# A change to a kernel

A Trainium2 kernel in raw Bass. Each change is traced through the code before it is run; then its result is given, and at the end why.

## The inputs

From the reference program:

~~~python
kernel_name = 'mk_prb_d2_jaxref_r8_d96c57'
~~~

The reference program's inputs, by name, type and shape:

~~~text
L0_attn_x: float32 [4, 1024, 128]
L0_attn_W_qkv: float32 [128, 384]
L0_attn_W_o: float32 [128, 128]
L0_ffn_wqkv: float32 [2, 128, 1536]
L0_ffn_q_scale: float32 [2, 64]
L0_ffn_k_scale: float32 [2, 64]
L0_ffn_wo: float32 [2, 512, 128]
L0_ffn_ln_g: float32 [2, 128]
L0_ffn_ln_b: float32 [2, 128]
L0_ffn_w1: float32 [2, 128, 682]
L0_ffn_b1: float32 [2, 682]
L0_ffn_w2: float32 [2, 341, 128]
L0_ffn_b2: float32 [2, 128]
L1_attn_Wq: float32 [128, 128]
L1_attn_Wk: float32 [128, 128]
L1_attn_Wv: float32 [128, 128]
L1_attn_Wo: float32 [128, 128]
L1_ffn_gate_w: float32 [8, 128]
L1_ffn_gate_b: float32 [8]
L1_ffn_w1: float32 [8, 128, 512]
L1_ffn_b1: float32 [8, 512]
L1_ffn_w2: float32 [8, 512, 128]
L1_ffn_b2: float32 [8, 128]
~~~

## The kernel

This version passes the check below. Parts that the changes do not touch are left out, as marked.

~~~python
import math
from contextlib import ExitStack
import numpy as np
import concourse.bass as bass
from concourse import mybir
F32 = mybir.dt.float32
BF16 = mybir.dt.bfloat16
U32 = mybir.dt.uint32
ALU = mybir.AluOpType
ACT = mybir.ActivationFunctionType
AX = mybir.AxisListType
B, T, D = 4, 1024, 128
NT = T // 128
# ... lines 14 to 16 left out
DEPTH, LH, LD = 2, 8, 64
INNER = LH * LD
WIN = 64
HID = int(D * 4 * 2 / 3)
# ... lines 21 to 26 left out
def constant_arrays():
    c = {}
    c["ident"] = np.eye(128, dtype=np.float32)
# ... lines 30 to 33 left out
    q = p % WIN
    allowed = (q <= j - 0) & (j <= q + WIN)
    window = np.where(allowed, 0.0, -BIG)
    first = np.where(allowed & ~((p < WIN) & (j < WIN)), 0.0, -BIG)
# ... lines 38 to 43 left out
    d = np.arange(D) % DH
    c["rope"] = np.stack([cos.T[d % half], sin.T[d % half] * np.where(d < half, -1.0, 1.0)[:, None]], axis=1).astype(np.float32)
    idx = np.arange(0, LD, 2, dtype=np.float32)
    inv = (np.float32(1.0) / np.float32(10000.0) ** (idx / np.float32(LD))).astype(np.float32)
# ... lines 48 to 50 left out
    base = ((idx + np.float32(0.4 * LD)) / np.float32(1.4 * LD)).astype(np.float32)
    power = ((t - T // 2) / np.float32(WIN // 2)).astype(np.float32)
    sc = base[None, :].astype(np.float64) ** power[:, None].astype(np.float64)
    sc = np.concatenate([sc, sc], -1)
    sign = np.where(np.arange(LD) < LD // 2, -1.0, 1.0)[None, :]
    tabs = np.stack([np.cos(fr) * sc * 8.0, np.sin(fr) * sc * sign * 8.0,
                     np.cos(fr) / sc, np.sin(fr) / sc * sign], axis=0)
    c["xpos"] = tabs.reshape(4, NT, 128, LD).transpose(2, 0, 1, 3).astype(np.float32).copy()
    return c
def build(nc, a, c, out):
    ctx = ExitStack()
    with ctx:
        taken = {}
        def sb(name, shape, dt=F32, where=ctx):
            taken[name] = taken.get(name, 0) + 1
            return where.enter_context(nc.sbuf_tensor(name if taken[name] == 1 else f"{name}_{taken[name]}", shape, dt))
        sems = {}
        def S(name):
            if name not in sems:
                sems[name] = ctx.enter_context(nc.semaphore(name))
            return sems[name]
        PS = ctx.enter_context(nc.psum_tensor("PS", [128, 8, 512], F32))
        parts_dram = nc.dram_tensor("parts_dram", (2, 128, 3, T), BF16, kind="Internal").ap()
        max_dram = nc.dram_tensor("max_dram", (HG, 3, GH * NT, 128), BF16, kind="Internal").ap()
        w_attn0 = sb("w_attn0", [128, 5, D])
        w_out0 = sb("w_out0", [128, D])
        w_attn1 = sb("w_attn1", [128, 5, D])
        w_out1 = sb("w_out1", [128, D])
        w_qkv = sb("w_qkv", [128, DEPTH, 3 * INNER])
        w_o = sb("w_o", [128, DEPTH, 4, D])
        w_up = sb("w_up", [128, DEPTH, 2 * HID])
        w_down = sb("w_down", [128, DEPTH, 3, D])
        b_up = sb("b_up", [128, DEPTH, 2, 3])
        b_down = sb("b_down", [128, DEPTH, D])
# ... lines 85 to 88 left out
        b_e2 = sb("b_e2", [NT * E, NT, D])
        ident = sb("ident", [128, 128])
# ... lines 91 to 96 left out
        xpos = sb("xpos", [128, DEPTH, 4, NT, LD])
        minus_half = sb("minus_half", [128, 2 * LH])
        tie = sb("tie", [128, E, E])
        x_tok = sb("x_tok", [128, NT, D])
        xs_tok = sb("xs_tok", [128, NT, D])
# ... lines 102 to 110 left out
        def end_phase():
            nc.all_engine_barrier()
            for s in sems.values():
                nc.gpsimd.sem_clear(s)
            nc.all_engine_barrier()
        with ExitStack() as tmp:
            windowf = sb("windowf", [128, 2, 128], F32, tmp)
            causalf = sb("causalf", [128, 2, 128], F32, tmp)
            xposf = sb("xposf", [128, 4, NT, LD], F32, tmp)
            scales = sb("scales", [128, DEPTH, 4, LD], F32, tmp)
            loads = [
                (w_attn0[:], a["w_attn0"]), (w_out0[:], a["w_out0"]), (w_attn1[:], a["w_attn1"]), (w_out1[:], a["w_out1"]),
                (w_qkv[:], a["w_qkv"]), (w_o[:], a["w_o"]), (w_up[:], a["w_up"]),
# ... lines 124 to 127 left out
                (ident[:], c["ident"]), (causalf[:], c["causal"]), (keep[:], c["keep"]), (windowf[:], c["window"]),
# ... lines 129 to 131 left out
            with nc.Block() as block:
# ... lines 133 to 146 left out
                def _(dve):
                    dve.wait_ge(S("weights_in"), 16 * len(loads))
                    dve.tensor_copy(identb[:], ident[:])
# ... lines 150 to 152 left out
                    for l in range(DEPTH):
                        for k in range(4):
                            dve.tensor_tensor(xpos[:, l, k], xposf[:, k], scales[:, l, k].unsqueeze(1).to_broadcast([128, NT, LD]), ALU.mult)
        end_phase()
        def layer_norm(block, x, dst, ready, tag, before_pow=None):
            @block.vector
            def _(dve):
# ... lines 160 to 167 left out
                dve.tensor_scalar(var_eps[:], mean_var[:, :, 1], 1e-5, None, ALU.add).then_inc(S(tag + "_var"), 1)
                dve.wait_ge(S(tag + "_rstd"), 1)
                for i in range(NT):
                    dve.tensor_scalar(dst[:, i, :], x[:, i, :], mean_var[:, i, 0:1], rstd[:, i:i + 1],
                                      ALU.subtract, ALU.mult).then_inc(S(tag + "_normed"), 1)
# ... lines 173 to 182 left out
        def shifted_evac(eng, copy, bank, half, sem):
            t0 = 512 * half
            copy(hT[0:64, t0:t0 + 512], PS[0:64, bank, :])
            n = 512 if half == 0 else 511
            return copy(hT[64:128, t0 + 1:t0 + 1 + n], PS[64:128, bank, 0:n])
        def act_copy(act):
            return lambda o, i: act.activation(o, i, ACT.Copy)
        def projections(block, w, xT, phi, Vst, r_q, r_k, scr, parts, Qs, Ks):
            @block.tensor
            def _(pe):
# ... lines 193 to 200 left out
                if phi:
                    pe.wait_ge(S("rotated"), 2)
                    pe.wait_ge(S("v_out"), 1)
                    for i in range(NT):
                        last = pe.transpose(PS[:, i // 4, 128 * (i % 4):128 * (i % 4) + 128], r_k[:, 128 * i:128 * i + 128], ident[:])
                    last.then_inc(S("k_turned"), 1)
            @block.vector
            def _(dve):
                link = chain(dve, S("proj_dve"))
                for n, r in enumerate((r_q, r_k)):
# ... lines 211 to 215 left out
                    if phi:
                        link(dve.tensor_tensor(r[:], scr[:, 0], scr[:, 1], ALU.add))
                        dve.tensor_scalar(scr[:, 0], r[:], 0.0, None, ALU.min).then_inc(S("phi_in"), 1)
                        dve.wait_ge(S("phi_out"), n + 1)
                        dve.scalar_tensor_tensor(r[:], r[:], 0.0, scr[:, 1], ALU.max, ALU.add).then_inc(S("rotated"), 1)
                    else:
                        dve.tensor_tensor(r[:], scr[:, 0], scr[:, 1], ALU.add).then_inc(S("rotated"), 1)
                    dve.wait_ge(S("rotated"), n + 1)
                    link(dve.tensor_copy(parts[:, n, 0], r[:]))
                    link(dve.tensor_tensor(scr[:, 0], r[:], parts[:, n, 0], ALU.subtract))
                    link(dve.tensor_copy(parts[:, n, 1], scr[:, 0]))
                    link(dve.tensor_tensor(scr[:, 1], scr[:, 0], parts[:, n, 1], ALU.subtract))
# ... lines 228 to 230 left out
            def _(act):
                if phi:
                    for n in range(2):
                        act.wait_ge(S("phi_in"), n + 1)
                        act.activation(scr[:, 1], scr[:, 0], ACT.Exp).then_inc(S("phi_out"), 1)
                act.wait_ge(S("proj_v"), 1)
                for j in range(2):
                    last = act.activation(Vst[:, 4 * j:4 * j + 4, :, 0:DH],
                                          PS[:, j, :].rearrange("p (i h d) -> p i h d", i=4, h=H), ACT.Copy)
# ... lines 240 to 260 left out
        def out_projection(pe_wait, block, y_tok, yT, w, dst, tag):
            @block.tensor
            def _(pe):
                pe_wait(pe)
                for i in range(NT):
                    last = pe.transpose(PS[:, i // 4, 128 * (i % 4):128 * (i % 4) + 128], y_tok[:, i, :], ident[:])
# ... lines 267 to 272 left out
            def _(act):
                act.wait_ge(S(tag + "_turned"), 1)
                for j in range(2):
                    act.activation(yT[:, 512 * j:512 * j + 512], PS[:, j, :], ACT.Copy).then_inc(S(tag + "_yT"), 1)
            @block.vector
            def _(dve):
                dve.wait_ge(S(tag + "_out"), 1)
                for j in range(2):
                    dve.tensor_tensor(dst[:, 4 * j:4 * j + 4, :], x_tok[:, 4 * j:4 * j + 4, :],
                                      PS[:, 2 + j, :].rearrange("p (i d) -> p i d", i=4), ALU.add)
        x_dram = a["x"].rearrange("b (i p) d -> b p i d", p=128)
        out_dram = out.rearrange("b (i p) d -> b p i d", p=128)
        with nc.Fori(0, B) as b:
            with nc.Block() as block:
# ... lines 287 to 289 left out
                layer_norm(block, x_tok, xs_tok, lambda dve: dve.wait_ge(S("x_in"), 16), "ln0")
                @block.tensor
                def _(pe):
                    for i in range(NT):
                        pe.wait_ge(S("ln0_normed"), i + 1)
                        last = pe.transpose(PS[:, i // 4, 128 * (i % 4):128 * (i % 4) + 128], xs_tok[:, i, :], ident[:])
# ... lines 296 to 298 left out
                def _(act):
                    for j in range(2):
                        act.wait_ge(S("xT_bank"), j + 1)
                        act.activation(xT[:, 512 * j:512 * j + 512], PS[:, j, :], ACT.Copy)
            end_phase()
            with ExitStack() as tmp:
                Vst = sb("Vst", [128, NT, H, SLOT], F32, tmp)
                y_tok = sb("y_tok", [128, NT, D], F32, tmp)
# ... lines 307 to 334 left out
                for m in range(N_UNITS + LEAD + 12):
# ... lines 336 to 343 left out
                    if GH <= n and n % GH == 0 and n // GH <= N_UNITS // GH:
                        order.append(("values", n // GH - 1))
# ... lines 346 to 349 left out
                with nc.Block() as block:
                    @block.tensor
                    def _(pe):
# ... lines 353 to 379 left out
                        def values(v):
                            g, k = divmod(v, len(blocks2))
                            i, lo, hi = blocks2[k]
                            pe.wait_ge(S("exp"), GH * (v + 1))
                            if k == 0 and g:
                                pe.wait_ge(S("O_copied"), g)
                            bank = lo // 512
                            for h in range(GH):
                                last = pe.matmul(PS[SLOT * h:SLOT * h + SLOT, 5 + bank, lo - 512 * bank:hi - 512 * bank],
                                                 Vst[:, i, GH * g + h, :], P[:, (GH * v + h) % NP, 0:hi - lo],
                                                 start=(i == 0), stop=(i == (3, NT - 1)[bank]))
                            last.then_inc(S("values"), 1)
                        def turn_max(g):
# ... lines 393 to 397 left out
                            pe.transpose(PS[0:GH * NT, 7, 0:128], mx[:, g % 2, :, :, 0], ident[:]).then_inc(S("m_turned"), 1)
                        def turn_out(g, j):
# ... lines 400 to 403 left out
                            for k in range(4):
                                i = 4 * j + k
                                last = pe.transpose(PS[:, 7, 128 * k:128 * k + 128], O[:, 128 * i:128 * i + 128], ident[:])
                            last.then_inc(S("O_turned"), 1)
                        for step, k in order:
                            if step == "max":
                                max_scores(k)
                            elif step == "key":
                                key_scores(k)
                            elif step == "values":
                                values(k)
                            elif step == "turn_max":
# ... lines 416 to 419 left out
                    def _(dve):
# ... lines 421 to 431 left out
                        def split(g):
# ... lines 433 to 438 left out
                            link(dve.tensor_tensor(mT2[:], mT[:], m_parts[:, 0], ALU.subtract))
                            link(dve.tensor_copy(m_parts[:, 1], mT2[:]))
                            link(dve.tensor_tensor(mT[:], mT2[:], m_parts[:, 1], ALU.subtract))
                            dve.tensor_copy(m_parts[:, 2], mT[:]).then_inc(S("m_parts"), 1)
                            dve.wait_ge(S("m_parts"), g + 1)
                        def normalise(g, j):
# ... lines 445 to 447 left out
                            dve.tensor_tensor(y_tok[:, 4 * j:4 * j + 4, 32 * g:32 * g + 32].rearrange("p i (h d) -> p i h d", h=GH),
                                              o[:, :, :, 0:DH], den[:].unsqueeze(3).to_broadcast([128, 4, GH, DH]), ALU.mult).then_inc(S("y"), 1)
                            dve.wait_ge(S("y"), 2 * g + j + 1)
                        for step, k in order:
# ... lines 452 to 455 left out
                            elif step == "turn_max":
                                split(k)
                            elif step == "turn_out":
                                normalise(*k)
                    @block.scalar
                    def _(act):
                        def copy_out(act, g):
                            act.wait_ge(S("values"), (g + 1) * len(blocks2))
                            if g:
                                act.wait_ge(S("O_turned"), 2 * g)
                            act.activation(O[:], PS[:, 5:7, :].rearrange("p a b -> p (a b)"), ACT.Copy).then_inc(S("O_copied"), 1)
                        for n in range(N_UNITS):
                            g, u = divmod(n, U)
                            i, lo, hi = blocks2[u // GH]
                            if u == 2 and g:
                                copy_out(act, g - 1)
                            act.wait_ge(S("key_scores"), n + 1)
                            if n >= NP:
                                act.wait_ge(S("values"), (n - NP) // GH + 1)
                            act.activation(P[:, n % NP, 0:hi - lo], PS[:, 3 + n % 2, 0:hi - lo], ACT.Exp,
                                           scale=1.0 / math.sqrt(DH)).then_inc(S("exp"), 1)
                        copy_out(act, HG - 1)
                    @block.gpsimd
                    def _(pool):
                        pool.memset(zero_rows[:], 0.0).then_inc(S("zero_rows"), 1)
                    @block.sync
                    def _(sp):
                        def stack(g):
                            if g >= 3:
                                sp.wait_ge(S("key_scores"), (g - 2) * U)
                            sp.dma_start(Qs[M_ROW:M_ROW + 3, g % 3], zero_rows[:]).then_inc(S(f"q_in{g}"), 16)
                            for k in range(6):
                                restack(sp, Qs[:, g % 3], 0, k, GH * g, GH, 0, T, S(f"q_in{g}"))
                                restack(sp, Ks[:, g % 3], 1, k, GH * g, GH, 0, T, S(f"k_in{g}"))
                        sp.wait_ge(S("zero_rows"), 1)
                        for g in range(3):
                            stack(g)
                        for g in range(HG):
                            sp.wait_ge(S("m_parts"), g + 1)
                            sp.dma_start(max_dram[g].rearrange("j r t -> r j t"), m_parts[:]).then_inc(S("m_out"), 16)
                            sp.wait_ge(S("m_out"), 16 * (g + 1))
                            sp.dma_start(Qs[M_ROW:M_ROW + 3, g % 3], max_dram[g].rearrange("j (h i) t -> j h (i t)", h=GH)).then_inc(S("m_in"), 16)
                            if g == 1:
                                stack(3)
                end_phase()
                with nc.Block() as block:
                    out_projection(lambda pe: None, block, y_tok, yT, w_out0, x_tok, "o0")
                end_phase()
            for l in range(DEPTH):
                with ExitStack() as tmp:
                    NV = 4
                    raw = sb("raw", [128, 2, 3, INNER], F32, tmp)
                    sq = sb("sq", [128, 2, INNER], F32, tmp)
                    ra = sb("ra", [128, 2, INNER], F32, tmp)
                    rb = sb("rb", [128, 2, INNER], F32, tmp)
                    ss = sb("ss", [128, 2, LH], F32, tmp)
                    nrm = sb("nrm", [128, 2, LH], F32, tmp)
                    qk = sb("qk", [128, 2, INNER], F32, tmp)
                    qT = sb("qT", [128, 2, 4, 128], F32, tmp)
# ... lines 515 to 529 stand in the diff
                        def _(pe):
                            for i in range(NT):
                                pe.transpose(PS[:, i // 4, 128 * (i % 4):128 * (i % 4) + 128], xs_tok[:, i, :], ident[:]).then_inc(S("h_turned"), 1)
                            def project(i):
                                if i == 0:
                                    pe.wait_ge(S("set"), 1)
                                    pe.wait_ge(S("hT"), 2)
                                else:
                                    pe.wait_ge(S("raw"), i)
                                for n in range(3):
                                    if n == 2 and i >= 4:
# ... lines 541 to 579 stand in the diff
                                        for g in range(2):
                                            last = pe.matmul(PS[64 * w:64 * w + 64, 5 + g, 128 * k:128 * k + 128],
                                                             qT[LD * g:LD * g + LD, i % 2, k, 64 * w:64 * w + 64],
                                                             kT[LD * g:LD * g + LD, k, 128 * i + 64 * w:128 * i + 64 * w + 128],
# ... lines 584 to 622 stand in the diff
                                act.wait_ge(S("h_turned"), 4 * (j + 1))
                                shifted_evac(act, act_copy(act), j, j, None).then_inc(S("hT"), 1)
                            def raw_qkv(i):
                                act.wait_ge(S("qkv"), i + 1)
                                if i >= 2:
                                    act.wait_ge(S("rot"), 2 * (i - 1))
# ... lines 629 to 661 stand in the diff
                            dve.memset(kT[:, :, 0:WIN], 0.0)
                            dve.memset(V_B[0:64, 0, :, 0:LD], 0.0)
                            dve.memset(hT[64:128, 0:1], 0.0)
                            for V in (V_A, V_B):
                                last = dve.memset(V[:, :, :, LD:LD + 1], 1.0)
                            last.then_inc(S("set"), 1)
                            def rotate(i):
                                dve.wait_ge(S("sq"), i + 1)
                                dve.reduce_sum(ss[:], sq[:].rearrange("p n (h d) -> p n h d", h=LH), AX.X).then_inc(S("ss"), 1)
                                if i:
                                    dve.wait_ge(S("qk"), i)
                                for n in range(2):
                                    x = raw[:, i % 2, n].rearrange("p (h a d) -> p h a d", h=LH, a=2)
                                    cos = xpos[:, l, 2 * n, i].unsqueeze(1).to_broadcast([128, LH, LD])
                                    sin = xpos[:, l, 2 * n + 1, i].rearrange("p (a d) -> p a d", a=2).unsqueeze(1).to_broadcast([128, LH, 2, LD // 2])
                                    dve.tensor_tensor(ra[:, n].rearrange("p (h d) -> p h d", h=LH), raw[:, i % 2, n].rearrange("p (h d) -> p h d", h=LH), cos, ALU.mult)
                                    dve.tensor_tensor(rb[:, n].rearrange("p (h a d) -> p h a d", h=LH, a=2), x[:, :, ::-1, :], sin, ALU.mult).then_inc(S("rot"), 1)
                                dve.wait_ge(S("rot"), 2 * (i + 1))
# ... lines 680 to 703 stand in the diff
                                last.then_inc(S("o"), 1)
# ... lines 705 to 719 stand in the diff
                                pool.wait_ge(S("ss"), i + 1)
                                if i:
                                    pool.wait_ge(S("qk"), i)
                                pool.tensor_scalar(nrm[:], ss[:], 1e-24, None, ALU.max).then_inc(S("norm2"), 1)
                                pool.wait_ge(S("norm2"), i + 1)
                                pool.tensor_tensor(nrm[:].rearrange("p n h -> p (n h)"), nrm[:].rearrange("p n h -> p (n h)"), minus_half[:, 0:2 * LH], ALU.pow).then_inc(S("nrm"), 1)
                        @block.sync
                        def _(sp):
                            sp.wait_ge(S("set"), 1)
                            for i in range(NT):
                                sp.wait_ge(S("raw"), i + 1)
                                v = raw[:, i % 2, 2].rearrange("p (h d) -> p h d", h=LH)
                                if i >= NV:
                                    sp.wait_ge(S("pv"), 2 * (i - NV + 1))
                                sp.dma_start(V_A[:, i % NV, :, 0:LD], v).then_inc(S(f"v_in{i % NV}"), 16)
                                sp.dma_start(V_B[64:128, i % NV, :, 0:LD], v[0:64]).then_inc(S(f"v_in{i % NV}"), 16)
                                if i + 1 < NT:
                                    if i + 1 >= NV:
                                        sp.wait_ge(S("pv"), 2 * (i + 2 - NV))
                                    sp.dma_start(V_B[0:64, (i + 1) % NV, :, 0:LD], v[64:128]).then_inc(S(f"v_low{(i + 1) % NV}"), 16)
                    end_phase()
                with ExitStack() as tmp:
                    hs = sb("hs", [128, NT, D], F32, tmp)
                    hn = sb("hn", [128, T], F32, tmp)
                    gl = sb("gl", [128, 2, 512], F32, tmp)
                    hid = sb("hid", [128, 3, T], F32, tmp)
                    with nc.Block() as block:
                        @block.sync
                        def _(sp):
                            sp.dma_start(hs[1:128, :, 64:], xs_tok[0:127, :, 64:]).then_inc(S("shift"), 16)
                            sp.dma_start(hs[0:1, 1:, 64:], xs_tok[127:128, 0:NT - 1, 64:]).then_inc(S("shift"), 16)
                        def first_token(pool):
                            pool.memset(hs[0:1, 0, 64:], 0.0).then_inc(S("first"), 1)
                        def ready(dve):
                            link = chain(dve, S("hs_dve"))
                            link(dve.tensor_copy(hs[:, :, 0:64], xs_tok[:, :, 0:64]))
                            dve.wait_ge(S("first"), 1)
                            dve.wait_ge(S("shift"), 32)
                        layer_norm(block, hs, hs, ready, "lnf", first_token)
                        @block.tensor
                        def _(pe):
                            for i in range(NT):
                                pe.wait_ge(S("lnf_normed"), i + 1)
                                last = pe.transpose(PS[:, i // 4, 128 * (i % 4):128 * (i % 4) + 128], hs[:, i, :], ident[:])
                                if i % 4 == 3:
                                    last.then_inc(S("hn_turned"), 1)
                            def up(n):
# ... lines 767 to 794 left out
                        def _(dve):
                            for j in range(2):
                                dve.wait_ge(S("hn_turned"), j + 1)
                                dve.tensor_scalar(hn[:, 512 * j:512 * j + 512], PS[:, j, :], ln_gb[:, l, 0:1], ln_gb[:, l, 1:2], ALU.mult, ALU.add).then_inc(S("hn"), 1)
                            dve.tensor_tensor(xs_tok[:], xs_tok[:], b_down[:, l].unsqueeze(1).to_broadcast([128, NT, D]), ALU.add).then_inc(S("xb"), 1)
                            for n in range(6):
                                j, cw = n // 3, HID_CHUNKS[n % 3][1]
                                dve.wait_ge(S("gelu"), n + 1)
                                dve.scalar_tensor_tensor(hid[0:cw, n % 3, 512 * j:512 * j + 512], PS[0:cw, 2 + 2 * (n % 2), :], b_up[0:cw, l, 0, n % 3:n % 3 + 1],
                                                         gl[0:cw, n % 2, :], ALU.add, ALU.mult).then_inc(S("hid"), 1)
                            dve.wait_ge(S("xb"), 1)
                            for j in range(2):
                                dve.wait_ge(S("down"), j + 1)
                                dve.tensor_tensor(xs_tok[:, 4 * j:4 * j + 4, :], xs_tok[:, 4 * j:4 * j + 4, :], PS[:, 6 + j, :].rearrange("p (i d) -> p i d", i=4), ALU.add)
                    end_phase()
            with nc.Block() as block:
                def both(dve):
                    link = chain(dve, S("both"))
                    link(dve.tensor_tensor(x_tok[:], x_tok[:], xs_tok[:], ALU.add))
                layer_norm(block, x_tok, xs_tok, both, "ln1")
                @block.tensor
                def _(pe):
                    for i in range(NT):
                        pe.wait_ge(S("ln1_normed"), i + 1)
                        last = pe.transpose(PS[:, i // 4, 128 * (i % 4):128 * (i % 4) + 128], xs_tok[:, i, :], ident[:])
# ... lines 820 to 822 left out
                def _(act):
                    for j in range(2):
                        act.wait_ge(S("xT_bank"), j + 1)
                        act.activation(xT[:, 512 * j:512 * j + 512], PS[:, j, :], ACT.Copy)
            end_phase()
            with ExitStack() as second:
                w_e1 = sb("w_e1", [128, E, EH], F32, second)
                w_e2 = sb("w_e2", [128, E, 4, D], F32, second)
                with ExitStack() as tmp:
# ... lines 832 to 834 left out
                    y_tok = sb("y_tok1", [128, NT, D], F32, tmp)
# ... lines 836 to 844 left out
                    k_tok = sb("k_tok", [128, NT, D], F32, tmp)
# ... lines 846 to 850 left out
                    with nc.Block() as block:
                        @block.tensor
                        def _(pe):
# ... lines 854 to 884 left out
                            def turn_out(i):
# ... lines 886 to 888 left out
                                for g in range(HG):
                                    last = pe.transpose(PS[:, 7, 128 * g:128 * g + 128], O[:, g, :], ident[:])
# ... lines 891 to 903 left out
                        def _(dve):
# ... lines 905 to 908 left out
                            def normalise(i):
# ... lines 910 to 913 left out
                                dve.tensor_tensor(y_tok[:, i, :].rearrange("p (g h d) -> p g h d", g=HG, h=GH), o[:, :, :, 0:DH],
                                                  den[:].unsqueeze(3).to_broadcast([128, HG, GH, DH]), ALU.mult).then_inc(S("y"), 1)
                            for i in range(NT):
                                for g in range(HG):
# ... lines 918 to 921 left out
                                    dve.tensor_tensor(A[:, n % 4], PS[:, 2 + n % 2, :].rearrange("p (k t) -> p k t", k=GH),
                                                      keep[:].unsqueeze(1).to_broadcast([128, GH, 128]), ALU.mult).then_inc(S("kept"), 1)
                                if i + 1 < NT:
# ... lines 925 to 927 left out
                                    dve.tensor_tensor(KV[:, (i + 1) % 2], PS[:, 6, :].rearrange("p (h s) -> p h s", h=H),
                                                      head_of[:].unsqueeze(2).to_broadcast([128, H, SLOT]), ALU.mult).then_inc(S("state"), 1)
# ... lines 930 to 933 left out
                        def _(act):
                            for i in range(NT):
# ... lines 936 to 938 left out
                                act.activation(O[:].rearrange("p g t -> p (g t)"), PS[:, 4 + i % 2, :], ACT.Copy).then_inc(S("O_copied"), 1)
# ... lines 940 to 954 left out
                with ExitStack() as tmp:
# ... lines 956 to 963 left out
                    with nc.Block() as block:
                        jobs = [(e, j) for e in range(E) for j in range(2)]
                        @block.tensor
                        def _(pe):
# ... lines 968 to 986 left out
                            for n in range(len(jobs)):
                                if n + 1 < len(jobs):
                                    up(n + 1)
                                if n == 0:
                                    pe.wait_ge(S("gw"), 1)
                                    pe.transpose(PS[0:NT * E, 7, 0:128], gw[:].rearrange("p i e -> p (i e)"), ident[:]).then_inc(S("gw_turned"), 1)
# ... lines 993 to 998 left out
                        def _(act):
                            act.wait_ge(S("gate_less"), 1)
                            act.activation(gate[:], gate[:], ACT.Exp).then_inc(S("gate_exp"), 1)
# ... lines 1002 to 1008 left out
                        def _(dve):
# ... lines 1010 to 1012 left out
                            link(dve.tensor_tensor(gate[:], PS[:, 7, 0:NT * E].rearrange("p (i e) -> p i e", i=NT), b_gate[:].unsqueeze(1).to_broadcast([128, NT, E]), ALU.add))
                            mine, other = gate[:].unsqueeze(3).to_broadcast(shape), gate[:].unsqueeze(2).to_broadcast(shape)
                            dve.tensor_tensor(gt[:], other, mine, ALU.is_gt)
                            link(dve.tensor_tensor(eq[:], other, mine, ALU.is_equal))
                            link(dve.tensor_tensor(eq[:].rearrange("p i e f -> p i (e f)"), eq[:].rearrange("p i e f -> p i (e f)"),
                                                   tie[:].rearrange("p e f -> p (e f)").unsqueeze(1).to_broadcast([128, NT, E * E]), ALU.mult))
                            link(dve.tensor_tensor(gt[:], gt[:], eq[:], ALU.add))
                            dve.reduce_sum(rank[:], gt[:], AX.X)
                            link(dve.reduce_max(top[:], gate[:], AX.X))
                            dve.tensor_tensor(gate[:], gate[:], top[:].unsqueeze(2).to_broadcast([128, NT, E]), ALU.subtract).then_inc(S("gate_less"), 1)
# ... lines 1023 to 1027 left out
                            dve.tensor_tensor(gw[:], gw[:], top[:].unsqueeze(2).to_broadcast([128, NT, E]), ALU.mult).then_inc(S("gw"), 1)
# ... lines 1029 to 1031 left out
                            for j in range(2):
                                link(dve.tensor_tensor(x_tok[:, 4 * j:4 * j + 4, :], x_tok[:, 4 * j:4 * j + 4, :], PS[:, 5 + j, :].rearrange("p (i d) -> p i d", i=4), ALU.add))
                            for n, (e, j) in enumerate(jobs):
# ... lines 1035 to 1037 left out
                                for k in range(4):
                                    i = 4 * j + k
                                    last = dve.scalar_tensor_tensor(x_tok[:, i, :], PS[:, 3 + n % 2, 128 * k:128 * k + 128], gw[:, i, e:e + 1], x_tok[:, i, :], ALU.mult, ALU.add)
# ... lines 1041 to 1047 left out
def lay_out(**i):
    import numpy as np
    n = {k: np.asarray(v) for k, v in i.items()}
    rot = (np.arange(D) // DH) * DH + (np.arange(D) % DH + DH // 2) % DH
    a = {"x": n["L0_attn_x"]}
    w = n["L0_attn_W_qkv"]
    q, k, v = w[:, :D], w[:, D:2 * D], w[:, 2 * D:]
# ... lines 1055 to 1060 left out
    a["w_o"] = n["L0_ffn_wo"].reshape(DEPTH, 4, 128, D).transpose(2, 0, 1, 3)
    a["w_up"] = n["L0_ffn_w1"].transpose(1, 0, 2)
    pad = np.zeros((DEPTH, 384, D), n["L0_ffn_w2"].dtype)
    pad[:, :HID] = n["L0_ffn_w2"]
    a["w_down"] = pad.reshape(DEPTH, 3, 128, D).transpose(2, 0, 1, 3)
# ... lines 1066 to 1071 left out
    swap = (np.arange(LD) + LD // 2) % LD
# ... lines 1073 to 1077 left out
    a["w_e2"] = n["L1_ffn_w2"].reshape(E, 4, 128, D).transpose(2, 0, 1, 3)
    blk = np.zeros((NT, E, NT, D), n["L1_ffn_b2"].dtype)
    for t in range(NT):
        blk[t, :, t] = n["L1_ffn_b2"]
    a["b_e2"] = blk.reshape(NT * E, NT, D)
    return {k: np.ascontiguousarray(v) for k, v in a.items()}
def kernel(**inputs):
# ... lines 1085 to 1098 left out
    out = nc.dram_tensor("out_0", (B, T, D), _mybir.dt.float32, kind="ExternalOutput").ap()
# ... lines 1100 to 1102 left out
~~~

## The check

Each version is built for the chip and then run in the instruction-level simulator with its race detector on. The run must end, and the outputs must be finite and agree with the reference within bounds. A version can fail by a data race, a semaphore race, a deadlock, NaN or inf, wrong values, a read of memory that it has not written, or a refusal by the build. The simulator fills memory that was never written with NaN and refuses most reads of bytes that still belong to an earlier tile. The race detector takes semaphore waits and drains, with what follows from them, as order. Queue order serves between TensorE's matmuls and transposes, except in the row-tile case below; on another engine it does not order a compute instruction's write after an earlier compute instruction's read, whatever the distance. It also counts as data races, when nothing orders them, two engines on one PSUM bank and 32-partition quadrant, reads included; two matmuls from different row tiles of one tiling mode into one bank and quadrant; and two Pool instructions in which different Q7 cores both read or both write the same 16 partitions, the cores being counted from each operand's start partition. A wait on an engine's compute instruction covers its earlier compute instructions. Most reads of SBUF or PSUM bytes last written under another tensor's name are refused, padding included.

## Change 1, to the kernel above

~~~diff
--- before.py
+++ after.py
@@ -515,15 +515,14 @@
                     kT = sb("kT", [128, 4, WIN + T], F32, tmp)
                     V_A = sb("V_A", [128, NV, LH, LD + 1], F32, tmp)
                     V_B = sb("V_B", [128, NV, LH, LD + 1], F32, tmp)
-                    sm = sb("sm", [128, LH, 128], F32, tmp)
+                    sm = sb("sm", [128, 2, LH, 128], F32, tmp)
                     PT = sb("PT", [128, LH, 128], F32, tmp)
                     mxl = sb("mxl", [128, LH], F32, tmp)
                     rd = sb("rd", [128, LH], F32, tmp)
                     o_tok = sb("o_tok", [128, INNER], F32, tmp)
                     oT = sb("oT", [128, 4, 128], F32, tmp)
                     with nc.Block() as block:
-                        def bank_uses(n, s):
-                            return min(s + 1, NT) + max(s - 1, 0) + (max(s - 2, 0) if n == 0 else 0)
+                        OUT_BANK = {0: 7, 1: 2}
                         def low_uses(i):
                             return (i - 1) // NV + 1 if i % NV else i // NV
                         @block.tensor
@@ -541,39 +540,40 @@
                                         pe.wait_ge(S("o"), i - 3)
                                     last = pe.matmul(PS[:, n, :], hT[:, 128 * i:128 * i + 128], w_qkv[:, l, INNER * n:INNER * n + INNER], start=True, stop=True)
                                 last.then_inc(S("qkv"), 1)
-                            def turn_qk(i):
-                                pe.wait_ge(S("qk"), i + 1)
-                                for n in range(2):
-                                    if i:
-                                        pe.wait_ge(S(f"bank{3 + n}"), bank_uses(n, i - 1))
-                                    for k in range(4):
-                                        last = pe.transpose(PS[:, 3 + n, 128 * k:128 * k + 128], qk[:, n, 128 * k:128 * k + 128], ident[:])
-                                    last.then_inc(S(f"turned_qk{n}"), 1)
                             def turn_o(i):
                                 pe.wait_ge(S("o"), i + 1)
-                                pe.wait_ge(S("bank3"), bank_uses(0, i + 2) + (i + 3 < NT))
                                 for k in range(4):
                                     last = pe.transpose(PS[:, 3, 128 * k:128 * k + 128], o_tok[:, 128 * k:128 * k + 128], ident[:])
                                 last.then_inc(S("o_turned"), 1)
-                            def turn_p(i):
-                                pe.wait_ge(S("p"), i + 1)
-                                for g in (1, 0):
-                                    s = i + 1
-                                    pe.wait_ge(S(f"bank{3 + g}"), bank_uses(g, s) + (s + 1 < NT) + (g == 0 and i >= 1))
-                                    for k in range(4):
-                                        last = pe.transpose(PS[:, 3 + g, 128 * k:128 * k + 128], sm[:, 4 * g + k, :], ident[:])
-                                    last.then_inc(S(f"turned_p{g}"), 1)
+                            def turn_p(g, i):
+                                if g == 1:
+                                    pe.wait_ge(S("p"), i + 1)
+                                elif i >= 1:
+                                    pe.wait_ge(S("o_features"), i)
+                                for k in range(4):
+                                    last = pe.transpose(PS[:, 3 + g, 128 * k:128 * k + 128], sm[:, i % 2, 4 * g + k, :], ident[:])
+                                last.then_inc(S(f"turned_p{g}"), 1)
+                            def turn_qk(n, i):
+                                if n == 1:
+                                    pe.wait_ge(S("qk"), i + 1)
+                                if i >= 2:
+                                    pe.wait_ge(S(f"p_features{n}"), i - 1)
+                                for k in range(4):
+                                    last = pe.transpose(PS[:, 3 + n, 128 * k:128 * k + 128], qk[:, n, 128 * k:128 * k + 128], ident[:])
+                                last.then_inc(S(f"turned_qk{n}"), 1)
                             def back(i):
-                                pe.wait_ge(S("bank3"), bank_uses(0, i + 2) + (i + 3 < NT) + 1)
+                                pe.wait_ge(S("o_features"), i + 1)
+                                if i:
+                                    pe.wait_ge(S("xs"), i)
                                 for k in range(4):
-                                    last = pe.matmul(PS[:, 7, 0:D], oT[:, k, :], w_o[:, l, k, :], start=(k == 0), stop=(k == 3))
+                                    last = pe.matmul(PS[:, 7, 512 - D:512], oT[:, k, :], w_o[:, l, k, :], start=(k == 0), stop=(k == 3))
                                 last.then_inc(S("back"), 1)
                             def scores(i):
                                 for n in range(2):
-                                    pe.wait_ge(S(f"bank{3 + n}"), bank_uses(n, i - 1) + 1 if i else 1)
+                                    pe.wait_ge(S(f"qk_features{n}"), i + 1)
+                                if i:
+                                    pe.wait_ge(S("less_max"), i)
                                 for g in range(2):
-                                    if i:
-                                        pe.wait_ge(S("p"), i)
                                     pe.matmul(PS[:, 5 + g, :], identb[:], windowb[:, min(i, 1)].rearrange("p r j -> p (r j)"), start=True, stop=False, skip_group_check=True)
                                 for k in range(4):
                                     for w in range(2):
@@ -584,39 +584,45 @@
                                                              start=False, stop=(k == 3), skip_group_check=True)
                                             if k == 3 and w == 1:
                                                 last.then_inc(S("scores"), 1)
-                            def values(i):
-                                pe.wait_ge(S(f"v_in{i % NV}"), 32 * (i // NV + 1))
-                                if i:
-                                    pe.wait_ge(S(f"v_low{i % NV}"), 16 * low_uses(i))
-                                for g, bank in ((1, 2), (0, 7)):
-                                    pe.wait_ge(S(f"bank{3 + g}"), bank_uses(g, i + 2))
-                                    if g == 1:
-                                        pe.wait_ge(S("raw"), min(i + 4, NT))
-                                    elif i:
-                                        pe.wait_ge(S("xs"), i)
-                                    for k in range(4):
-                                        for w, V in ((0, V_B), (1, V_A)):
-                                            last = pe.matmul(PS[64 * w:64 * w + 64, bank, 128 * k:128 * k + LD + 1],
-                                                             PT[:, 4 * g + k, 64 * w:64 * w + 64], V[:, i % NV, 2 * k + g, :], start=True, stop=True)
-                                    last.then_inc(S("pv"), 1)
+                            def values(g, i):
+                                if g == 1:
+                                    pe.wait_ge(S(f"v_in{i % NV}"), 32 * (i // NV + 1))
+                                    if i:
+                                        pe.wait_ge(S(f"v_low{i % NV}"), 16 * low_uses(i))
+                                    pe.wait_ge(S("raw"), min(i + 4, NT))
+                                elif i:
+                                    pe.wait_ge(S("o"), i)
+                                pe.wait_ge(S(f"p_features{g}"), i + 1)
+                                for k in range(4):
+                                    for w, V in ((0, V_B), (1, V_A)):
+                                        last = pe.matmul(PS[64 * w:64 * w + 64, OUT_BANK[g], (LD + 1) * k:(LD + 1) * (k + 1)],
+                                                         PT[:, 4 * g + k, 64 * w:64 * w + 64], V[:, i % NV, 2 * k + g, :], start=True, stop=True)
+                                last.then_inc(S("pv"), 1)
                             project(0)
                             project(1)
-                            turn_qk(0)
+                            turn_qk(1, 0)
+                            turn_qk(0, 0)
                             for s in range(NT + 2):
-                                if s + 2 < NT:
-                                    project(s + 2)
-                                if s + 1 < NT:
-                                    turn_qk(s + 1)
-                                if s >= 2:
-                                    turn_o(s - 2)
-                                if 1 <= s <= NT:
-                                    turn_p(s - 1)
-                                if s >= 2:
-                                    back(s - 2)
                                 if s < NT:
                                     scores(s)
                                 if 1 <= s <= NT:
-                                    values(s - 1)
+                                    turn_p(1, s - 1)
+                                if s >= 2:
+                                    turn_o(s - 2)
+                                if s + 2 < NT:
+                                    project(s + 2)
+                                if 1 <= s <= NT:
+                                    turn_p(0, s - 1)
+                                if s + 1 < NT:
+                                    turn_qk(1, s + 1)
+                                if s >= 2:
+                                    back(s - 2)
+                                if 1 <= s <= NT:
+                                    values(1, s - 1)
+                                if s + 1 < NT:
+                                    turn_qk(0, s + 1)
+                                if 1 <= s <= NT:
+                                    values(0, s - 1)
                         @block.scalar
                         def _(act):
                             for j in range(2):
@@ -629,33 +635,43 @@
                                     act.wait_ge(S(f"v_in{(i - 2) % NV}"), 32 * ((i - 2) // NV + 1))
                                     act.wait_ge(S(f"v_low{(i - 1) % NV}"), 16 * low_uses(i - 1))
                                 act.activation(raw[:, i % 2].rearrange("p n d -> p (n d)"), PS[:, 0:3, :].rearrange("p n d -> p (n d)"), ACT.Copy).then_inc(S("raw"), 1)
+                            def squares(i):
                                 act.wait_ge(S("raw"), i + 1)
                                 if i:
                                     act.wait_ge(S("ss"), i)
                                 act.activation(sq[:], raw[:, i % 2, 0:2], ACT.Square).then_inc(S("sq"), 1)
-                            def features(i):
+                            def weights_out(g, i):
+                                act.wait_ge(S(f"turned_p{g}"), i + 1)
+                                act.activation(PT[:, 4 * g:4 * g + 4].rearrange("p k t -> p (k t)"), PS[:, 3 + g, :], ACT.Copy).then_inc(S(f"p_features{g}"), 1)
+                            def q_out(i):
                                 act.wait_ge(S("turned_qk0"), i + 1)
-                                act.activation(qT[:, i % 2].rearrange("p k t -> p (k t)"), PS[:, 3, :], ACT.Copy).then_inc(S("bank3"), 1)
+                                act.activation(qT[:, i % 2].rearrange("p k t -> p (k t)"), PS[:, 3, :], ACT.Copy).then_inc(S("qk_features0"), 1)
+                            def k_out(i):
                                 act.wait_ge(S("turned_qk1"), i + 1)
-                                act.activation(kT[:, :, WIN + 128 * i:WIN + 128 * i + 128], PS[:, 4, :].rearrange("p (k t) -> p k t", k=4), ACT.Copy).then_inc(S("bank4"), 1)
-                            raw_qkv(0)
-                            raw_qkv(1)
-                            features(0)
+                                act.activation(kT[:, :, WIN + 128 * i:WIN + 128 * i + 128], PS[:, 4, :].rearrange("p (k t) -> p k t", k=4), ACT.Copy).then_inc(S("qk_features1"), 1)
+                            for i in range(2):
+                                raw_qkv(i)
+                                squares(i)
+                            k_out(0)
+                            q_out(0)
                             for s in range(NT + 2):
+                                if 1 <= s <= NT:
+                                    weights_out(1, s - 1)
+                                if s >= 2:
+                                    act.wait_ge(S("o_turned"), s - 1)
+                                    act.activation(oT[:].rearrange("p k t -> p (k t)"), PS[:, 3, :], ACT.Copy).then_inc(S("o_features"), 1)
+                                if s < NT:
+                                    act.wait_ge(S("less_max"), s + 1)
+                                    act.activation(sm[:, s % 2], sm[:, s % 2], ACT.Exp).then_inc(S("p"), 1)
                                 if s + 2 < NT:
                                     raw_qkv(s + 2)
+                                if 1 <= s <= NT:
+                                    weights_out(0, s - 1)
+                                if s + 2 < NT:
+                                    squares(s + 2)
                                 if s + 1 < NT:
-                                    features(s + 1)
-                                if s >= 2:
-                                    act.wait_ge(S("o_turned"), s - 1)
-                                    act.activation(oT[:].rearrange("p k t -> p (k t)"), PS[:, 3, :], ACT.Copy).then_inc(S("bank3"), 1)
-                                if 1 <= s <= NT:
-                                    for g in (1, 0):
-                                        act.wait_ge(S(f"turned_p{g}"), s)
-                                        act.activation(PT[:, 4 * g:4 * g + 4].rearrange("p k t -> p (k t)"), PS[:, 3 + g, :], ACT.Copy).then_inc(S(f"bank{3 + g}"), 1)
-                                if s < NT:
-                                    act.wait_ge(S("less_max"), s + 1)
-                                    act.activation(sm[:], sm[:], ACT.Exp).then_inc(S("p"), 1)
+                                    k_out(s + 1)
+                                    q_out(s + 1)
                         @block.vector
                         def _(dve):
                             link = chain(dve, S("local_dve"))
@@ -680,24 +696,24 @@
                                 link(dve.tensor_tensor(ra[:], ra[:], rb[:], ALU.add))
                                 dve.wait_ge(S("nrm"), i + 1)
                                 if i:
-                                    dve.wait_ge(S("turned_qk1"), i)
+                                    dve.wait_ge(S("turned_qk0"), i)
                                 dve.tensor_tensor(qk[:].rearrange("p n (h d) -> p (n h) d", h=LH), ra[:].rearrange("p n (h d) -> p (n h) d", h=LH),
                                                   nrm[:].rearrange("p n h -> p (n h)").unsqueeze(2).to_broadcast([128, 2 * LH, LD]), ALU.mult).then_inc(S("qk"), 1)
                             def less_max(i):
-                                if i:
-                                    dve.wait_ge(S("turned_p0"), i)
+                                if i >= 2:
+                                    dve.wait_ge(S("turned_p0"), i - 1)
                                 for g in range(2):
                                     dve.wait_ge(S("scores"), 2 * i + 2)
                                     s = PS[:, 5 + g, :].rearrange("p (k j) -> p k j", k=4)
                                     link(dve.reduce_max(mxl[:, 4 * g:4 * g + 4], s, AX.X))
-                                    last = dve.tensor_tensor(sm[:, 4 * g:4 * g + 4, :], s, mxl[:, 4 * g:4 * g + 4].unsqueeze(2).to_broadcast([128, 4, 128]), ALU.subtract)
+                                    last = dve.tensor_tensor(sm[:, i % 2, 4 * g:4 * g + 4, :], s, mxl[:, 4 * g:4 * g + 4].unsqueeze(2).to_broadcast([128, 4, 128]), ALU.subtract)
                                 last.then_inc(S("less_max"), 1)
                             def over_sum(i):
                                 if i:
                                     dve.wait_ge(S("o_turned"), i)
-                                for g, bank in ((1, 2), (0, 7)):
+                                for g in (1, 0):
                                     dve.wait_ge(S("pv"), 2 * i + 2 - g)
-                                    o = PS[:, bank, :].rearrange("p (k s) -> p k s", k=4)
+                                    o = PS[:, OUT_BANK[g], 0:4 * (LD + 1)].rearrange("p (k s) -> p k s", k=4)
                                     link(dve.reciprocal(rd[:, 4 * g:4 * g + 4], o[:, :, LD]))
                                     last = dve.tensor_tensor(o_tok[:].rearrange("p (k g d) -> p k g d", k=4, g=2)[:, :, g, :], o[:, :, 0:LD],
                                                              rd[:, 4 * g:4 * g + 4].unsqueeze(2).to_broadcast([128, 4, LD]), ALU.mult)
@@ -705,15 +721,15 @@
                             rotate(0)
                             rotate(1)
                             for s in range(NT + 2):
+                                if s < NT:
+                                    less_max(s)
+                                if s + 2 < NT:
+                                    rotate(s + 2)
                                 if s >= 2:
                                     dve.wait_ge(S("back"), s - 1)
-                                    dve.tensor_tensor(xs_tok[:, s - 2, :], xs_tok[:, s - 2, :], PS[:, 7, 0:D], ALU.add).then_inc(S("xs"), 1)
-                                if s < NT:
-                                    less_max(s)
+                                    dve.tensor_tensor(xs_tok[:, s - 2, :], xs_tok[:, s - 2, :], PS[:, 7, 512 - D:512], ALU.add).then_inc(S("xs"), 1)
                                 if 1 <= s <= NT:
                                     over_sum(s - 1)
-                                if s + 2 < NT:
-                                    rotate(s + 2)
                         @block.gpsimd
                         def _(pool):
                             for i in range(NT):
~~~

### Trace

Step 1. The hunks, in order.
- Hunk 1: `sm` becomes `[128, 2, LH, 128]`, `bank_uses` goes, and `OUT_BANK = {0: 7, 1: 2}` arrives.
- Hunk 2 (PE): `turn_qk` and `turn_p` are split per group, with banks 3 and 4. Semaphores `bank3`/`bank4` become `qk_features{n}`, `p_features{g}` and `o_features`. `back` moves to columns 384:512 of bank 7, and gains a wait on `xs`. `scores` waits on `less_max` instead of `p`.
- Hunk 3 (PE): `values` is split per g. Its columns are packed at 65k in banks 2 and 7, and its bank 7 wait changes from `xs` to `o`. The step order is new.
- Hunk 4 (ACT): `squares`, `weights_out`, `q_out` and `k_out` are separate, in a new order.
- Hunk 5 (DVE): `rotate` waits on `turned_qk0`, `less_max` uses `sm[:, i % 2]`, and `over_sum` reads the packed columns.
- Hunk 6 (DVE): the order becomes less_max, rotate, xs, over_sum.

Step 2. Shapes. `values` writes (LD+1)*4 = 260 fp32 columns at most, and `back` uses 384:512. Both fit in 512 and are disjoint. Offsets of 65 fp32 are 4-byte aligned. `sm` grows by 8*128*4 = 4096 B per partition; the full total cannot be formed from the printed lines. `o` is viewed as `0:4 * (LD + 1)` with "(k s)", k=4, so s=65 and index LD=64 is the sum column. The layouts agree.

Step 3. Does a start flag in bank 7 destroy a partial sum? The Trainium skill's PSUM page says a first matmul clears bits over the whole bank and quadrants, not data. `back` issues its four matmuls together, and `values(0, .)` uses single complete matmuls. No group is open across another, so this closes.

Step 4. Banks 3 and 4. In step s, bank 3 goes turn_o(s-2), turn_p(0,s-1), turn_qk(0,s+1).
- Before turn_o, scores(s) waits `qk_features0` >= s+1, which covers the q_out(s) read. For s = 8 and 9, where there is no scores: at s=8 the last bank 3 use is values-era turn_p(0,6), as turn_qk(0,8) does not exist, and its read is covered by values(0,6) waiting `p_features0` >= 7. At s=9, values(0,7) waited for 8.
- turn_p(0,s-1) waits `o_features` >= s-1, exactly the oT copy of s-2.
- turn_qk(0,s+1) waits `p_features0` >= s, the copy of s-1.
- Bank 4 has the same pattern with `qk_features1` and `p_features1`; turn_p(1,7) at s=8 follows values(1,6), which waited `p_features1` >= 7.
These close.

Step 5. `sm`. less_max(2) writes slot 0 and waits `turned_p0` >= 1, so turn_p(0,0) is complete, and turn_p(1,0) before it. Exp waits `less_max` s+1. turn_p(1,i) waits `p` >= i+1, and turn_p(0,i) follows it. Banks 5 and 6: scores(i) waits `less_max` >= i, the only reader. `PT` and `oT` are rewritten only after a transpose that PE issued after the previous readers, and that transpose's semaphore covers them.

Step 6. Bank 2. project(s+2) with s+2 >= 4 waits `o` >= s-1, so over_sum(s-2) has read. values(1,s-1) waits `raw` >= min(s+3, 8), the ACT copy of project(s+2). At s=7 and 8, without a project, turn_o(s-2) has waited `o` >= s-1. This bank is ordered.

Step 7. Deadlock at a middle step, s=3. rotate(5) waits `sq` >= 6 and `turned_qk0` >= 5.
- The latter is turn_qk(0,4), which follows back(1) and values(1,2) on PE. back(1) needs `xs` >= 1 (DVE step 2) and `o_features` >= 2. values(1,2) needs `raw` >= 6, from raw_qkv(5).
- raw_qkv(5) needs project(5), which needs `o` >= 2 from DVE step 2, and `rot` >= 8, from rotate(3).
- ACT exp(3) needs less_max(3), which comes before rotate(5) on DVE.
- The sync queue at i=3 needs `pv` >= 2, for values(0).
Nothing in this chain needs DVE's xs(1) or over_sum(2), which come after rotate(5). At s=9 only turn_o(7), its oT copy, back(7) and the last add remain. No cycle appears.

Step 8. Bank 7. Who reads it? DVE reads it twice per step: `PS[:, 7, 512 - D:512]` for xs, and the g=0 half of over_sum. PE writes it in `back` and in `values(0, .)`.
- back(i) against over_sum(i): `o_features` i+1 follows `o_turned` i+1, which follows `o` i+1. Ordered.
- back(i) against the add of i-1: `xs` >= i. Ordered.
- over_sum(i) reading bank 7 waits `pv` >= 2i+2. Ordered after values(0,i).
- values(0,i) against over_sum(i-1): `o` >= i. Ordered.
- Is values(0,i) ordered against the add that reads back(i-1)? The old line was `pe.wait_ge(S("xs"), i)`. It is now `pe.wait_ge(S("o"), i)`.

Step 9. Run s=2. PE issues back(0), values(1,1), turn_qk(0,3), values(0,1). values(0,1) waits `o` >= 1 and `p_features0` >= 2. `o` = 1 comes from over_sum(0), in DVE step 1. The DVE add for back(0) stands in DVE step 2, after less_max(2) and rotate(4), and it waits only for `back` >= 1. Could another wait cover it?
- `p_features0` >= 2 comes from weights_out(0,1), after exp(2), which waited `less_max` >= 3. That reaches DVE only as far as less_max(2), ahead of the add.
- `raw` >= 5 needs `rot` >= 6, from rotate(2), in DVE step 0.
- turn_qk(1,3) needs `qk` >= 4, from rotate(3), in DVE step 1.
- back(0) has i=0 and does not wait on `xs`; back(1), one step later, waits `xs` >= 1, after values(0,1).
So values(0,1) and the add have no order in either direction: the add does not wait for `pv` 4, and the matmuls do not wait for `xs` 1.

Step 10. Do disjoint columns save it? The add reads columns 384:512 of bank 7 on all partitions, and values writes 0:260 on partitions 0:64 and 64:128. The Trainium skill's PSUM page says a TensorE write with a VectorE read on one bank and quadrant collides even at disjoint columns. The delay is also no shield: rotate(4) waits for turn_qk(0,3), issued just before values(0,1), so the add falls near those matmuls. The same gap recurs at each s from 2 to 8.

Step 11. Remaining places. The pool and sync blocks keep their waits. `qk` is rewritten after `turned_qk0` >= i, now the last transpose of each pair, which is right for the new order 1 then 0.

Step 12. The forecast is a bank conflict on PSUM bank 7 between values(0,1) and the `xs` add of back(0), first met in layer 0 at s=2. It follows from missing order on every schedule. Values, deadlock and uninitialised reads found no fault.

Verdict before the run: it fails with a data race (chance of passing: 5 in 100).

### Result

The version failed with a data race.

~~~text
PsumBankConflict: PSUM bank conflict (core 0): DVE READ(PS) and the earlier PE WRITE(PS) both use PSUM bank 7, partitions 0-31, and nothing orders them: the earlier instruction is PE instruction #1072 and engine DVE is only synchronized with PE instructions through #1065.
Prior Instruction I-3285 :  PE Matmult out=[dt.float32@PS_set+3779:[[4096, 64], [1, 65]]] in=[dt.float32@V_B_set+910:[[2080, 128], [1, 65]], dt.float32@PT_set+384:[[1024, 128], [1, 64]]] start_tensor_calc=True stop_tensor_calc=True tile_size=(128, 64) tile_position=(0, 0) 
Current Instruction I-3985 : DVE TensorTensor wait:S[back]>=1 out=[dt.float32@xs_tok_set:[[1024, 128], [1, 128]]] in=[dt.float32@xs_tok_set:[[1024, 128], [1, 128]], dt.float32@PS_set+3968:[[4096, 128], [1, 128]]] op=AluOpType.add  update:S[xs]++1
~~~

## Trying a fix

Steps 8 and 9 already found it. The message's bank 7, partitions 0-31, are the earlier write I-3285 (`values(0, .)`, column 3779 - 3584 = 195) and the add I-3985 reading from column 384. `S("o")` does not cover that add; `S("xs")` does.

~~~diff
--- before.py
+++ after.py
@@ -592,5 +592,5 @@
                                     pe.wait_ge(S("raw"), min(i + 4, NT))
                                 elif i:
-                                    pe.wait_ge(S("o"), i)
+                                    pe.wait_ge(S("xs"), i)
                                 pe.wait_ge(S(f"p_features{g}"), i + 1)
                                 for k in range(4):
~~~

`xs` reaches i at the add of `back(i - 1)`, in DVE step i + 1, after `over_sum(i - 1)`, so one wait covers both bank 7 readers. The risk is a deadlock: that add follows `less_max(i + 1)` and `rotate(i + 3)`, but their transposes, projections and squares, and `back(i - 1)`, all precede `values(0, i)`. No cycle appears. A race hidden behind this one, in left-out lines, remains possible. Chance of passing: 92 in 100.

The patched version passed the check.

The run confirms that the restored `xs` wait orders bank 7; no chip ran the patched version. It cures the fault and undoes only the faulty line. `values(0, i)` can no longer overlap `rotate(i + 3)` or the add of `back(i - 1)`. The forecast's "squares" need a reason of their own: `squares(i + 3)` stands on ACT after the `p_features0` increment that `values(0, i)` waits for, and precedes `values(0, i)` only through the new wait. It does not wait for `values(0, i)`, so no cycle follows. `back`'s own `xs` wait is now redundant.

## Why change 1 failed

The deciding rule, in the check and in the PSUM page of the Trainium skill, is bank × quadrant, disjoint columns included. In the passing kernel, `elif i:` with `pe.wait_ge(S("xs"), i)` gave the order for both bank 7 readers. A chip would be harmed whenever the two accesses overlap in time: `PSUM_COLLISION` and wrong read data (not run).

The trace in hindsight. Step 9 decided it, and step 10 rightly denied that disjoint columns help.

Step 6 leaves out one case where it names "s=7 and 8, without a project". With NT = 8, `if s + 2 < NT` already fails at s=6, so the steps without a project that issue `values` are 6, 7 and 8. The `turn_o(s-2)` wait covers s=6 as well, so the step's finding stands.

The patched version keeps all other changed lines and passed, so the check found no fault in the new bank 3 and 4 waits, the step order or the space for `sm`.

To carry over. When a change swaps a wait that guards a PSUM bank, list every access, read or write, that another engine makes to the same bank and quadrant, whatever its columns. Check that each is ordered with the guarded access, one way or the other, by the new wait or by another one.
